# A change to a kernel

A Trainium2 kernel in raw Bass. Each change is traced through the code before it is run; then its result is given, and at the end why.

## The inputs

From the reference program:

~~~python
kernel_name = 'mk_macaron_d2_jaxref_r8_dc19f5'
~~~

The reference program's inputs, by name, type and shape:

~~~text
L0_attn_hidden: float32 [16, 256, 128]
L0_attn_W_in: float32 [1544, 128]
L0_attn_conv_w: float32 [256, 1, 4]
L0_attn_conv_b: float32 [256]
L0_attn_W_dt: float32 [256, 8]
L0_attn_b_dt: float32 [256]
L0_attn_A_log: float32 [8]
L0_attn_D: float32 [8]
L0_attn_W_out: float32 [128, 256]
L0_attn_g_in: float32 [128]
L0_attn_g_out: float32 [256]
L0_ffn_gate_w: float32 [128, 8]
L0_ffn_gate_b: float32 [8]
L0_ffn_w1: float32 [8, 128, 512]
L0_ffn_b1: float32 [8, 512]
L0_ffn_w2: float32 [8, 512, 128]
L0_ffn_b2: float32 [8, 128]
L0_ffn_ln_g: float32 [128]
L0_ffn_ln_b: float32 [128]
L1_attn_w_qkvw: float32 [128, 512]
L1_attn_w_out: float32 [128, 128]
L1_ffn_w_gate: float32 [352, 128]
L1_ffn_w_up: float32 [352, 128]
L1_ffn_w_down: float32 [128, 352]
~~~

## The kernel

This version passes the check below. Parts that the changes do not touch are left out, as marked.

~~~python
import math
import concourse.bass as bass
from concourse import mybir
from contextlib import ExitStack
FP32 = mybir.dt.float32
FP32R = mybir.dt.float32r
BF16 = mybir.dt.bfloat16
INT32 = mybir.dt.int32
ALU = mybir.AluOpType
ACT = mybir.ActivationFunctionType
AX = mybir.AxisListType
ds = bass.ds
P = 128
B, S, D = 16, 256, 128
# ... lines 15 to 19 left out
class Chain:
    def __init__(self, engine, sem, base=0):
        self.engine, self.sem, self.base, self.n = engine, sem, base, 0
    def link(self, ins):
        self.mark(ins)
        self.engine.wait_ge(self.sem, self.base + self.n)
    def mark(self, ins):
        ins.then_inc(self.sem, 1)
        self.n += 1
def stage_tools(nc, ctx, name):
    def sb(what, shape, dt=FP32):
        return ctx.enter_context(nc.sbuf_tensor(f"{name}_{what}", shape, dt))
    def ps(what, shape, dt=FP32):
        return ctx.enter_context(nc.psum_tensor(f"{name}_{what}", shape, dt))
    return sb, ps
def semaphores(nc, stage):
    def sems(names):
        return [nc.alloc_semaphore(name=f"{stage}_{n}") for n in names.split()]
    return sems
def consts(nc, k):
    sb, ps = stage_tools(nc, k.ctx, "const")
    k.x = sb("x", [P, TILES, D])
    k.ident = sb("ident", [P, P])
    k.x_loaded = [k.ctx.enter_context(nc.semaphore(f"x_loaded_{i}")) for i in range(len(X_PIECES))]
    k.ident_ready = k.ctx.enter_context(nc.semaphore("ident_ready"))
    with nc.Block() as block:
        @block.gpsimd
        def _(pool):
            nc.gpsimd.memset(k.ident[:, :], 0.0).then_inc(k.ident_ready, 1)
            pool.wait_ge(k.ident_ready, 1)
            nc.gpsimd.affine_select(out=k.ident[:, :], in_=k.ident[:, :], compare_op=ALU.not_equal, fill=1.0,
                                    base=0, pattern=[[-1, P]], channel_multiplier=1).then_inc(k.ident_ready, 1)
E, F = 8, 512
FC = F // P
TEMP = 0.9
CT = 4
CW = CT * P
# ... lines 57 to 62 left out
NB = FULL + HALF
TAIL = E
REGION = TILES * P // CW + 1
SLOTS = [s for i in range(FULL) for s in ([i, FULL + i // 2] if i % 2 and i // 2 < HALF else [i])]
WIDTH = [CW if s < FULL else HW for s in SLOTS]
# ... lines 68 to 70 left out
HBUFS = 8
# ... lines 72 to 79 left out
ARENA, ARENA_R = 19200, (2 * HBUFS + 4) * CW
PADS = 4
EXTRA = PADS
PAD_ROUNDS = ((EXTRA + E) // PADS - 1, E // PADS - 1)
assert EXTRA * CW >= (E - 1) * HW
class Carver:
    def __init__(self, arena, size):
        self.arena, self.size, self.at = arena, size, 0
    def take(self, *shape):
        count = math.prod(shape)
        flat = self.arena[:, self.at:self.at + count]
        self.at += count
        assert self.at <= self.size
        names = "abcd"[:len(shape)]
        return flat.rearrange(f"p ({' '.join(names)}) -> p {' '.join(names)}", **dict(zip(names, shape)))
def moe_place(nc, k):
    m = Names()
    sems = semaphores(nc, "moe")
# ... lines 98 to 112 left out
    m.gate_in, m.small, m.w1_hi, m.w2_hi, m.pack_ready = sems("gate_in small w1_hi w2_hi pack_ready")
    m.eps_set, m.patterns, m.line_set, m.bias_turned = sems("eps_set patterns line_set bias_turned")
    m.pool_const, m.pad_moved, m.bias_set, m.bias_stored = sems("pool_const pad_moved bias_set bias_stored")
    m.padded = [nc.alloc_semaphore(name=f"moe_padded_{i}") for i in range(PADS)]
# ... lines 117 to 120 left out
    sb, ps = stage_tools(nc, k.stage, "moe")
# ... lines 122 to 124 left out
    m.before, m.ones = sb("before", [P, P]), sb("ones", [P, P])
    m.prefer, m.region, m.index, m.steps, m.order, m.half, m.turn = (
        sb(n, [P, w]) for n, w in (("prefer", E), ("region", E), ("index", E), ("steps", 2 * E), ("order", NB), ("half", HALF), ("turn", TAIL)))
    m.eps = sb("eps", [P, 1])
    m.rows = sb("rows", [E * FC + E, P])
# ... lines 130 to 143 left out
def moe_small_loads(k, act, gate_w, gate_b, b1, b2, ln_g, ln_b):
# ... lines 145 to 147 left out
    act.dma_start(m.ln_g[:, :], ln_g.partition_broadcast(P)).then_inc(m.small, 16)
    act.dma_start(m.ln_b[:, :], ln_b.partition_broadcast(P)).then_inc(m.small, 16)
    act.dma_start(m.rows[0:E * FC, :], b1.rearrange("e (c p) -> (e c) p", p=P)).then_inc(m.small, 16)
    act.dma_start(m.rows[E * FC:, :], b2).then_inc(m.small, 16)
# ... lines 152 to 155 left out
def moe_consts(nc, k, t, ctx):
    m = k.moe
    sb, ps = stage_tools(nc, ctx, "moe_setup")
    tp = t.banks[:, 4, 0:E * FC + E]
    line = sb("line", [P, 5 * E + NB + HALF + TAIL], INT32)
    parts = []
    for to in (m.prefer, m.region, m.index, m.steps, m.order, m.half, m.turn):
        at = parts[-1][1].stop if parts else 0
# ... lines 164 to 186 left out
        for to, where in parts:
            nc.vector.tensor_copy(to[:, :], line[:, where])
    def tensor_late(pe):
        pe.wait_ge(m.small, 4 * 16)
        nc.tensor.transpose(tp, m.rows[:, :], k.ident[0:E * FC + E, 0:E * FC + E]).then_inc(m.bias_turned, 1)
    def vector_late(dve):
        dve.wait_ge(m.small, 4 * 16)
# ... lines 194 to 196 left out
        nc.vector.tensor_copy(m.biases[:, :, 0:FC], tp[:, 0:E * FC].rearrange("p (e c) -> p e c", c=FC)).then_inc(m.bias_set, 1)
        nc.vector.tensor_copy(m.biases[:, :, FC], tp[:, E * FC:]).then_inc(m.bias_set, 1)
    engines.gpsimd, engines.vector, engines.tensor_late, engines.vector_late = gpsimd, vector, tensor_late, vector_late
    return engines
def moe_layer(nc, k, layer, loads=None):
    with ExitStack() as ctx:
        sb, ps = stage_tools(nc, ctx, f"moe{layer}")
        t = Names()
        t.gates = sb("gates", [P, TILES, TOP])
        t.tab = sb("tab", [P, 2 * NB + E], INT32)
        t.w = sb("w", [P, WBUFS, WROW], FP32R)
        t.arena, t.rounded = sb("arena", [P, ARENA]), sb("rounded", [P, ARENA_R], FP32R)
        routing = Carver(t.arena, ARENA)
        t.rows, t.pad, t.xt = routing.take(TOP, TILES, XROW), routing.take(PADS, CT, XROW), routing.take(2, CW)
# ... lines 211 to 216 stand in the diff
        with nc.Block() as block:
            @block.sync
            def _(sp):
                if layer == 0:
                    loads.big(sp)
                route.sync(sp)
                ffn.sync(sp)
                join.sync(sp)
            @block.tensor
            def _(pe):
                route.tensor(pe)
                ffn.tensor(pe)
            @block.scalar
            def _(act):
                if layer == 0:
                    loads.small(act)
                route.scalar(act)
                ffn.scalar(act)
                join.scalar(act)
            @block.vector
            def _(dve):
                if layer == 0:
                    first.vector(dve)
                route.vector(dve)
                ffn.vector(dve)
                join.vector(dve)
            @block.gpsimd
            def _(pool):
                if layer == 0:
                    first.gpsimd(pool)
                route.gpsimd(pool)
                ffn.gpsimd(pool)
                join.gpsimd(pool)
def load_block_weights(m, t, engine, b):
    at = NB + SLOTS[b]
    e = engine.value_load(t.tab[0:1, at:at + 1], min_val=0, max_val=E - 1)
    engine.dma_start(t.w[:, b % WBUFS, :].bitcast(FP32), m.wpack[ds(e, 1)].rearrange("n p w -> (n p) w")).then_inc(m.w_in[b % WBUFS], 16)
def moe_route(nc, k, layer, t, ctx, first):
    m = k.moe
    sb, ps = stage_tools(nc, ctx, f"route{layer}")
    stat, mv = sb("stat", [P, TILES, 6]), sb("mv", [P, TILES, 2])
    sd, rstd, shift = (sb(n, [P, TILES]) for n in ("sd", "rstd", "shift"))
    rows, pad = t.rows, t.pad
# ... lines 260 to 264 left out
    kept, place = sb("kept", [P, 2, CT, E]), sb("place", [P, 2, CT, E])
    part = sb("part", [P, 2, TOP, CT, E])
    step, cum = sb("step", [P, E]), sb("cum", [P, CHUNKS + 1, E])
    where, idx = sb("where", [P, TOP, TILES]), sb("idx", [P, TOP, TILES], INT32)
    count, over, blocks, odd, last, last_odd, gap, at_odd = (sb(n, [P, w]) for n, w in (
        ("count", E), ("over", 2 * E * E), ("blocks", 2 * E), ("odd", E), ("last", E), ("last_odd", E), ("gap", E), ("at_odd", E)))
    beyond, jump, ahead = sb("beyond", [P, NB, E]), sb("jump", [P, NB, E]), sb("ahead", [P, 2, NB])
    row, owner = sb("row", [P, NB]), sb("owner", [P, NB])
    mine, mine_row, mine_of = (sb(n, [P, TAIL, E]) for n in ("mine", "mine_row", "mine_of"))
    taken, odd_row, odd_of, drop = (sb(n, [P, TAIL]) for n in ("taken", "odd_row", "odd_of", "drop"))
# ... lines 275 to 281 stand in the diff
    engines = Names()
    def sync(sp):
        def fill(i, block):
            if i >= PADS:
                sp.wait_ge(m.pad_moved, PAD_ROUNDS[0] * layer + i // PADS)
            sp.dma_start(block.rearrange("(p t) d -> p t d", p=P), pad[:, i % PADS, :, :]).then_inc(m.padded[i % PADS], 16)
        def fill_after(i, e):
            at = sp.value_load(t.tab[0:1, 2 * NB + e:2 * NB + e + 1], min_val=0, max_val=(E * REGION - 1) * CW)
            fill(i, m.xg[ds(at, CW), :])
        extra = EXTRA if layer == 0 else 0
        if layer == 0:
            for e in range(E):
# ... lines 294 to 302 left out
                    sp.dma_start(m.wpack[:, :, BIAS:].rearrange("e p w -> p e w"), m.biases[:, :, :]).then_inc(m.bias_stored, 16)
                if e == 1:
                    for i in range(EXTRA):
# ... lines 306 to 311 stand in the diff
            fill_after(extra + e, e)
        for u in range(RAW):
            sp.wait_ge(m.packed[u], 16 * (E // RAW))
        sp.wait_ge(m.bias_stored, 16)
        for b in range(WBUFS):
            load_block_weights(m, t, sp, b)
        for e in range(PADS, E):
            fill_after(extra + e, e)
# ... lines 320 to 325 stand in the diff
            if c >= 2:
                pe.wait_ge(m.xt_ready, base + c - 1)
            for i in range(CT):
                done = nc.tensor.transpose(tp[:, c % 2, i * P:(i + 1) * P], rows[:, 0, CT * c + i, 0:D], k.ident[:, :])
# ... lines 330 to 338 left out
        def before_me(c):
# ... lines 340 to 345 left out
            for i in range(CT - 1):
                rest = CT - 1 - i
                nc.tensor.matmul(out[:, i + 1:, :], m.ones[:, :],
                                 kept[:, c % 2, i, :].unsqueeze(1).broadcast_to([P, rest, E]), start=False, stop=False)
# ... lines 350 to 365 left out
        pe.wait_ge(m.dve_pos, 4 * (base + CHUNKS - 1) + 2)
        nc.tensor.matmul(tot, m.ones[:, :], cum[:, CHUNKS, :], start=True, stop=True).then_inc(m.total_done, 1)
# ... lines 368 to 373 stand in the diff
            act.wait_ge(m.mv_ready, base + c + 1)
            nc.scalar.activation(sd[:, tiles], mv[:, tiles, 1], ACT.Sqrt, bias=m.eps[:, :]).then_inc(m.sd_ready, 1)
        def normalised(c):
            act.wait_ge(m.rstd_ready, base + c + 1)
            for i in range(CT * c, CT * c + CT):
                done = nc.scalar.activation(rows[:, 0, i, 0:D], k.x[:, i, :], ACT.Identity, scale=rstd[:, i:i + 1],
                                            bias=shift[:, i:i + 1])
            done.then_inc(m.xn_ready, 1)
        def columns(c):
# ... lines 383 to 385 left out
            nc.scalar.activation(xt[:, c % 2, :], tp[:, c % 2, :], ACT.Copy).then_inc(m.xt_ready, 1)
        def second_rows(c):
            tiles = slice(CT * c, CT * c + CT)
            act.wait_ge(m.xn_ready, base + c + 1)
            nc.scalar.activation(rows[:, 1, tiles, 0:D], rows[:, 0, tiles, 0:D], ACT.Copy).then_inc(m.rows_ready, 1)
# ... lines 391 to 419 left out
    def vector(dve):
# ... lines 421 to 431 left out
        def scale(c):
            tiles = slice(CT * c, CT * c + CT)
            dve.wait_ge(m.sd_ready, base + c + 1)
            nc.vector.reciprocal(rstd[:, tiles], sd[:, tiles]).then_inc(m.dve_ln, 1)
# ... lines 436 to 438 left out
        def select(c):
# ... lines 440 to 457 left out
            nc.vector.tensor_tensor(kept[:, u, :, :], one[:, u, 0, :, :], one[:, u, 1, :, :], ALU.add).then_inc(m.kp_ready, 1)
# ... lines 459 to 467 left out
        def positions(c):
# ... lines 469 to 478 left out
            nc.vector.tensor_reduce(where[:, :, tiles], part[:, u, :, :, :], AX.X, ALU.add).then_inc(m.dve_pos, 1)
            dve.wait_ge(m.dve_pos, n + 3)
            nc.vector.tensor_copy(idx[:, :, tiles], where[:, :, tiles]).then_inc(m.idx_ready, 1)
        def weight_lo(e):
# ... lines 483 to 487 left out
            nc.vector.tensor_tensor(m.pack[:, u, W2L:W2L + F], m.raw2[:, u, :, :].rearrange("p c d -> p (c d)"),
                                    hi[:, W2H:W2H + F], ALU.subtract).then_inc(m.pack_ready, 1)
        def next_pads(r):
            done = r + (PAD_ROUNDS[0] + 1) * layer
            for j in range(PADS):
                dve.wait_ge(m.padded[j], 16 * done)
            ids = pad[:, :, :, D].bitcast(INT32)
            nc.vector.tensor_scalar(ids, ids, PADS * CW, None, ALU.add).then_inc(m.pad_moved, 1)
        def tables():
# ... lines 497 to 527 left out
            ch.link(nc.vector.tensor_reduce(taken[:, :], mine[:, :, :], AX.X, ALU.add))
            ch.link(nc.vector.tensor_reduce(odd_row[:, :], mine_row[:, :, :], AX.X, ALU.add))
            ch.link(nc.vector.tensor_reduce(odd_of[:, :], mine_of[:, :, :], AX.X, ALU.add))
            for mix, other in ((row, odd_row), (owner, odd_of)):
                ch.link(nc.vector.tensor_tensor(drop[:, :], taken[:, :], mix[:, NB - TAIL:], ALU.mult))
                ch.link(nc.vector.tensor_tensor(other[:, :], other[:, :], drop[:, :], ALU.subtract))
# ... lines 534 to 537 left out
        def gates():
            n = 2 * layer
            nc.vector.tensor_tensor(dd[:, :], tops[:, 1, :], tops[:, 0, :], ALU.subtract).then_inc(m.dd_ready, 1)
            dve.wait_ge(m.exp_ready, layer + 1)
            nc.vector.tensor_scalar(den[:, :], ex[:, :], 1.0, None, ALU.add).then_inc(m.dve_gate, 1)
            dve.wait_ge(m.dve_gate, n + 1)
# ... lines 544 to 549 stand in the diff
        scale(0)
        moments(1)
        if layer == 0:
            dve.wait_ge(m.gate_in, 32)
        for c in range(CHUNKS):
            if c + 1 < CHUNKS:
                scale(c + 1)
# ... lines 557 to 566 left out
                    next_pads(1)
        tables()
        gates()
# ... lines 570 to 575 stand in the diff
        nc.gpsimd.iota(rows[:, :, :, D].bitcast(INT32), pattern=[[1, TOP], [TOP * P, TILES]], base=0, channel_multiplier=TOP)\
            .then_inc(m.pool_const, 1)
        pool.wait_ge(m.pool_const, 4 * layer + 1)
        nc.gpsimd.iota(pad[:, :, :, D].bitcast(INT32), pattern=[[CW, PADS], [1, CT]],
# ... lines 580 to 584 left out
        for c in range(CHUNKS):
            pool.wait_ge(m.rows_ready, base + c + 1)
            pool.wait_ge(m.idx_ready, base + c + 1)
            for i in range(CT * c, CT * c + CT):
                for j in range(TOP):
                    nc.gpsimd.indirect_dma_start(m.xg[:, :], bass.IndirectOffsetOnAxis(ap=idx[:, j, i:i + 1], axis=0),
                                                 rows[:, j, i, :], None).then_inc(m.scattered, 16)
# ... lines 592 to 596 left out
def moe_blocks(nc, k, layer, t):
    m = k.moe
    carve = Carver(t.arena, ARENA)
# ... lines 600 to 606 left out
    def loaded(b, bufs):
        return 16 * (layer * len(range(b % bufs, NB, bufs)) + b // bufs + 1)
    engines = Names()
    def sync(sp):
        def load_rows(b):
# ... lines 612 to 616 left out
            at = sp.value_load(t.tab[0:1, slot:slot + 1], min_val=0, max_val=(E * REGION + EXTRA) * CW - width)
# ... lines 618 to 628 left out
    def tensor(pe):
        def turn_in(b):
            g = g0 + b
            pe.wait_ge(m.x_in[b % XBUFS], loaded(b, XBUFS))
# ... lines 633 to 645 left out
        def up_part(b, f):
            g, w, u = g0 + b, t.w[:, b % WBUFS, :], b % 2
            s, cols = FC * g + f, slice(0, WIDTH[b])
            bank = up[:, f % UP_BANKS, cols]
            if f == 0:
                pe.wait_ge(m.xtl_ready, g + 1)
                pe.wait_ge(m.w_in[b % WBUFS], loaded(b, WBUFS))
# ... lines 653 to 657 left out
            nc.tensor.matmul(bank, lo, xth[:, u, cols], start=False, stop=True).then_inc(m.up_done, 1)
        def down_part(b, f):
            g, w = g0 + b, t.w[:, b % WBUFS, :]
            cols = slice(0, WIDTH[b])
# ... lines 662 to 684 left out
    def scalar(act):
# ... lines 686 to 691 left out
        def hidden(b, f):
            s = FC * (g0 + b) + f
            cols = slice(0, WIDTH[b])
# ... lines 695 to 721 left out
    def vector(dve):
        def x_lo(b):
            dve.wait_ge(m.xth_ready, g0 + b + 1)
            cols = slice(0, WIDTH[b])
            nc.vector.tensor_tensor(xtl[:, b % 2, cols], tin[:, cols], xth[:, b % 2, cols].bitcast(FP32), ALU.subtract).then_inc(m.xtl_ready, 1)
        def hidden_lo(b, f):
            g, i, cols = g0 + b, (FC * b + f) % HBUFS, slice(0, WIDTH[b])
# ... lines 729 to 733 left out
        def rows(b):
# ... lines 735 to 764 left out
def moe_combine(nc, k, layer, t, ctx):
    m = k.moe
    sb, ps = stage_tools(nc, ctx, f"join{layer}")
    carve = Carver(t.arena, ARENA)
# ... lines 769 to 773 left out
    def loaded(c):
# ... lines 775 to 784 left out
    def scalar(act):
        def weighted(c):
# ... lines 787 to 789 left out
            for i in range(CT):
                done = nc.scalar.activation(part[:, c % 2, i, :], z[:, c % ZBUFS, i, 1, :], ACT.Copy,
                                            scale=t.gates[:, CT * c + i, 1:2])
# ... lines 793 to 813 left out
    def vector(dve):
# ... lines 815 to 831 left out
        def scale(c):
            tiles = slice(CT * c, CT * c + CT)
            dve.wait_ge(m.ysd_ready, base + c + 1)
            nc.vector.reciprocal(rstd[:, tiles], sd[:, tiles]).then_inc(m.dve_fin, 1)
# ... lines 836 to 864 left out
HEADS, STATE, TAPS = 8, 64, 4
INNER = 256
HD = INNER // HEADS
# ... lines 868 to 875 left out
def ssm_place(nc, k):
    m = Names()
    sb, ps = stage_tools(nc, k.stage, "ssm")
# ... lines 879 to 888 left out
    m.neghalf = sb("neghalf", [P, BLK])
    k.ssm = m
def ssm_place_setup(nc, k, carve):
    m = k.ssm
    m.rows, m.wt = carve.take(2 * PAIRS, P), carve.take(2 * PAIRS, P)
    m.rows_dt, m.wo_rows = carve.take(P)[0:HEADS, :], carve.take(INNER)
    m.gi, m.go = carve.take(1), carve.take(KB)
    m.wdt, m.bdt, m.mean = carve.take(KB, HEADS), carve.take(KB), carve.take(KB, HEADS)
# ... lines 897 to 903 stand in the diff
        sp.dma_start(m.rows[:, 2 * j:2 * j + 2, :],
                     k.W_in[row:row + 2 * P, :].rearrange("(a p) d -> p a d", p=P)).then_inc(m.rows_in, 16)
    sp.dma_start(m.rows_dt[:, :], k.W_in[2 * INNER + 2 * HEADS * STATE:, :]).then_inc(m.rows_in, 16)
    sp.dma_start(m.wo_rows[:, :], k.W_out).then_inc(m.rows_in, 16)
SMALL_LOADS = 4 + 3 * KB + HEADS
SETUP_STEPS = 13 + 2 * KB
def ssm_small_loads(k, act, first, step):
    m = k.ssm
    loads = [(m.gi[:, :], k.g_in.unsqueeze(1)), (m.alog[:, :], k.A_log.partition_broadcast(P)),
             (m.cw[:, :, :], k.conv_w.rearrange("(c p) o t -> p c (o t)", p=P)),
             (m.wdt[:, :, :], k.W_dt.rearrange("(c p) r -> p c r", p=P))]
    for c in range(KB):
        part = slice(c * P, (c + 1) * P)
        loads += [(m.cb[:, c:c + 1], k.conv_b[part].unsqueeze(1)), (m.go[:, c:c + 1], k.g_out[part].unsqueeze(1)),
                  (m.bdt[:, c:c + 1], k.dt_bias[part].unsqueeze(1))]
    for h in range(HEADS):
        at = HD * (h % 4)
        loads.append((m.dcol[at:at + HD, h // 4:h // 4 + 1], k.D_skip[h:h + 1].partition_broadcast(HD)))
    assert len(loads) == SMALL_LOADS
    for dst, src in loads[first::step]:
        act.dma_start(dst, src).then_inc(m.small_in, 16)
def ssm_patterns(nc, k, pool):
    m = k.ssm
    for n, (t, v) in enumerate([(m.later32, 1.0), (m.upto, 1.0), (m.masked32, MASKED), (m.ones32, 1.0)]):
        nc.gpsimd.memset(t[:, :], v).then_inc(m.consts, 1)
    nc.gpsimd.memset(m.mean[:, :, :], 1.0 / HD).then_inc(m.consts, 1)
    nc.gpsimd.memset(m.ones[:, :], 1.0)
    nc.gpsimd.memset(m.neghalf[:, :], -0.5)
    pool.wait_ge(m.consts, 5)
# ... lines 933 to 935 left out
    keep(m.later32[:, :], 0, [[-1, P]], 1, ALU.is_gt).then_inc(m.consts, 1)
    keep(m.upto[:, :], 0, [[1, P]], -1, ALU.is_ge).then_inc(m.consts, 1)
    keep(m.masked32[:, :], 0, [[-1, P]], 1, ALU.is_gt).then_inc(m.consts, 1)
    keep(m.mean[:, :, :], 0, [[P, KB], [-HD, HEADS]], 1, ALU.is_ge).then_inc(m.consts, 1)
    pool.wait_ge(m.consts, 9)
    keep(m.mean[:, :, :], HD - 1, [[-P, KB], [HD, HEADS]], -1, ALU.is_ge).then_inc(m.consts, 1)
def ssm_setup_tensor(nc, k, pe, tp):
    m = k.ssm
    tq, tw = tp[:, 3, INNER:INNER + HEADS], tp[:, 3, INNER + HEADS:INNER + 3 * HEADS]
    pe.wait_ge(m.rows_in, 16 * (PAIRS + 2))
# ... lines 946 to 948 left out
        last = nc.tensor.transpose(tp[:, 3, c * P:(c + 1) * P], m.wo_rows[:, c * P:(c + 1) * P], k.ident[:, :])
    last.then_inc(m.turned, 1)
    pe.wait_ge(m.small_in, 16 * SMALL_LOADS)
    pe.wait_ge(m.consts, 10)
# ... lines 953 to 955 left out
        last = nc.tensor.matmul(tw[:, 0:HEADS], m.bdt[:, c:c + 1].broadcast_to([P, P]), m.mean[:, c, :],
                                start=c == 0, stop=c == KB - 1)
    last.then_inc(m.mm_set, 1)
    pe.wait_ge(m.dve_set, 5 + KB)
    nc.tensor.matmul(tw[:, HEADS:2 * HEADS], m.rows_dt[:, :], m.tiny[:, :], start=True, stop=True).then_inc(m.mm_set, 1)
def ssm_setup_scalar(nc, k, act):
    m = k.ssm
    act.wait_ge(m.small_in, 16 * SMALL_LOADS)
    nc.scalar.activation(m.neg_a[:, :], m.alog[:, :], ACT.Exp).then_inc(m.act_set, 1)
def ssm_setup_vector(nc, k, dve, tp):
    m = k.ssm
    tq, tw = tp[:, 3, INNER:INNER + HEADS], tp[:, 3, INNER + HEADS:INNER + 3 * HEADS]
    dve.wait_ge(m.small_in, 16 * SMALL_LOADS)
    dve.wait_ge(m.mm_set, 1)
    ch = Chain(dve, m.dve_set)
    ch.mark(nc.vector.tensor_copy(m.tiny[:, :], tq[0:HEADS, :]))
    ch.mark(nc.vector.tensor_copy(m.b_dt[:, :], tw[:, 0:HEADS]))
    dve.wait_ge(m.turned, 1)
# ... lines 974 to 977 left out
    dve.wait_ge(m.mm_set, 2)
    ch.link(nc.vector.tensor_scalar(m.tiny2[:, :], tw[:, HEADS:2 * HEADS], m.gi[:, :], None, ALU.mult))
    dve.wait_ge(m.consts, 10)
    dve.wait_ge(m.act_set, 1)
# ... lines 982 to 991 left out
def ssm_layer(nc, k):
    m = k.ssm
    with ExitStack() as ctx:
        sb, ps = stage_tools(nc, ctx, "ssm_l")
# ... lines 996 to 999 left out
        v, av, ev, ln, sp, a = (sb(n, [P, BLK, HEADS]) for n in ("v", "av", "ev", "ln", "sp", "a"))
# ... lines 1001 to 1016 left out
        sems = semaphores(nc, "ssm")
        q.pads, q.stats, q.xc_ready, q.sq_ready, q.dvar = sems("pads stats xc_ready sq_ready dvar")
# ... lines 1019 to 1038 left out
        with nc.Block() as block:
            @block.tensor
            def _(pe):
# ... lines 1042 to 1069 left out
                def project_dt(b, u):
                    pe.wait_ge(q.htl_ready, b + 1)
                    pe.wait_ge(q.zs_ready, b)
                    for t in range(BLK):
                        cols = slice(t * P, (t + 1) * P)
                        last = split3(dt_ps[:, t, :], hth[:, u, cols], htl[:, u, cols], m.wdth[:, :], m.wdtl[:, :])
                    last.then_inc(q.dt_psum, 1)
                def transpose_xs(b, u, behind):
# ... lines 1078 to 1080 left out
                    for t in range(BLK):
                        for c in range(KB):
                            at = t * INNER + c * P
# ... lines 1084 to 1106 left out
                def cb_pair(b, u, p):
# ... lines 1108 to 1110 left out
                    for t, cut in ((0, slice(0, S)), (1, slice(S, W_SPAN))):
                        at, to = slice(t * P, (t + 1) * P), slice(t * P, S)
# ... lines 1113 to 1249 left out
            def _(dve):
# ... lines 1251 to 1402 left out
            def _(pool):
# ... lines 1404 to 1446 left out
QB = 16
I = 352
IK = 3
GU_BLOCKS, H_BLOCKS = D // QB, I // QB
SCALE_MIN = 1e-12
EXP_BITS = 0x7F800000
# ... lines 1453 to 1465 stand in the diff
    q.rstd_ready, q.xn_ready, q.xscale, q.xt_ready, q.xq_own = sems("rstd_ready xn_ready xscale xt_ready xq_own")
# ... lines 1467 to 1529 stand in the diff
    with ExitStack() as ctx:
        sb, ps = stage_tools(nc, ctx, f"fp4_{layer}")
# ... lines 1532 to 1537 left out
        sg, h, ht, hr, hq = (sb(n, [P, CT, I]) for n in ("sg", "h", "ht", "hr", "hq"))
        hnb = CT * H_BLOCKS
        hamax, hwide, hscale, hinv = (sb(n, [P, hnb]) for n in ("hamax", "hwide", "hscale", "hinv"))
        hqt = sb("hqt", [P, 2, IK, P])
        xt_ps = ps("xt_ps", [P, CW])
        g_ps, u_ps, ht_ps = (ps(n, [P, 2, 512]) for n in ("g_ps", "u_ps", "ht_ps"))
        o_ps = ps("o_ps", [P, CT, D])
# ... lines 1545 to 1552 left out
        with nc.Block() as block:
            @block.tensor
            def _(pe):
# ... lines 1556 to 1560 left out
                def gate_up(c, u, t):
# ... lines 1562 to 1566 left out
                    nc.tensor.matmul(u_ps[:, t % 2, 0:I], left, m.wu[:, :], start=True, stop=True).then_inc(q.gu_psum, 1)
# ... lines 1568 to 1598 left out
            def _(act):
                def normalised(c):
                    act.wait_ge(q.shift_ready, base + c + 1)
                    act.wait_ge(q.xs_ready, base + c)
                    for t in range(CT):
                        last = nc.scalar.activation(xn[:, t:t + 1, :], k.x[:, ds(CT * c + t, 1), :], ACT.Identity,
                                                    scale=rstd[:, t:t + 1], bias=shift[:, t:t + 1])
# ... lines 1606 to 1618 left out
                def chunk(c, u, first=False, normalise=True, last=False):
                    for t in range(CT):
                        act.wait_ge(q.gu_psum, CT * (base + c) + t + 1)
                        nc.scalar.activation(sg[:, t, :], g_ps[:, t % 2, 0:I], ACT.Silu).then_inc(q.sg_ready, 1)
# ... lines 1623 to 1639 left out
            def _(dve):
                def quotient(ch, src, quot, rounder, amax, wide, inv, nb, between=None):
                    blocks = lambda x: x.rearrange("p (n q) -> p n q", q=QB)
# ... lines 1643 to 1707 left out
            def _(pool):
# ... lines 1709 to 1711 left out
                def scale_x(c):
# ... lines 1713 to 1718 left out
                    blocks = "p t (n q) -> p (t n) q"
                    nc.gpsimd.tensor_tensor(xq[:, :, :].rearrange(blocks, q=QB), xt[:, :, :].rearrange(blocks, q=QB),
                                            xscale[:, :].unsqueeze(2).broadcast_to([P, xnb, QB]), ALU.mult).then_inc(q.xq_ready, 1)
                def scale_h(c, t, first):
# ... lines 1723 to 1731 left out
                    blocks = "p (n q) -> p n q"
# ... lines 1733 to 1746 left out
AH, AR = 16, 16
GROUPS, PAIR = 4, 2
HALF_B = 8
UNITS = GROUPS * B // HALF_B
GW = D
NF = 16
PF = NF // 2
PART = AH * PF * AH
ROW = PF * AH
BATCHES_C = CT * P // S
V0_DVE, V_CUT = 4, 8
WRITES = HALF_B
def attention_layer(nc, k, w_qkvw, w_out, scratch):
    with ExitStack() as ctx:
        sb, ps = stage_tools(nc, ctx, "attn")
        qkvw = sb("qkvw", [P, UNITS, GW, AH])
        wo = sb("wo", [P, D])
        neghalf = sb("neghalf", [P, CT])
        sems = semaphores(nc, "attn")
# ... lines 1766 to 1782 left out
                def _(sp):
                    sp.dma_start(wq[:, :], w_qkvw).then_inc(q.loaded, 16)
                    sp.dma_start(wo[:, :], w_out).then_inc(q.loaded, 16)
                @block.tensor
                def _(pe):
                    with pe.Fori(0, CHUNKS // 2) as i:
                        for u in range(2):
                            pe.wait_ge(q.xn_ready, 2 * i + u + 1)
                            pe.wait_ge(q.xt_copied, 2 * i + u + 1)
                            for t in range(CT):
                                last = nc.tensor.transpose(tp[:, u, t * P:(t + 1) * P], xn[:, u, t, :], k.ident[:, :])
                            last.then_inc(q.t_psum, 1)
                    pe.wait_ge(q.loaded, 32)
                    pe.wait_ge(q.xt_copied, 2 + CHUNKS)
                    for n in range(ALL):
                        half, h = divmod(n, AH)
                        if n >= 4:
                            pe.wait_ge(q.p_dve if n % 2 else q.p_act, (n - 4) // 2 + 1)
                        nc.tensor.matmul(pp[:, n % 4, :], by_h[:, h, half * P:(half + 1) * P], wq[:, :], start=True, stop=True).then_inc(q.p_psum, 1)
# ... lines 1802 to 1808 left out
                def _(act):
                    nc.scalar.sem_inc(q.xt_copied, 2)
                    def squares(c, u):
                        act.wait_ge(q.xc_ready, c + 1)
                        for t in range(CT):
                            last = nc.scalar.activation(sq[:, t, :], xc[:, u, t, :], ACT.Square, accum_out=ss[:, u, t:t + 1])
                        last.then_inc(q.sq_ready, 1)
                    def copy_xt(c, u):
                        act.wait_ge(q.t_psum, c + 1)
                        cols = by_h[:, :, ds(c * BATCHES_C * AR, BATCHES_C * AR)].rearrange("p h (b r) -> p h b r", r=AR)
                        nc.scalar.activation(cols, tp[:, u, :].rearrange("p (b h r) -> p h b r", h=AH, r=AR), ACT.Copy)\
                            .then_inc(q.xt_copied, 1)
                    squares(0, 0)
                    with act.Fori(0, CHUNKS // 2 - 1) as i:
                        for u in range(2):
                            squares(2 * i + u + 1, 1 - u)
                            copy_xt(2 * i + u, u)
                    squares(CHUNKS - 1, 1)
                    copy_xt(CHUNKS - 2, 0)
                    copy_xt(CHUNKS - 1, 1)
                    copy_out(act, lambda o, i: nc.scalar.activation(o, i, ACT.Copy), q.p_act, 0)
                @block.vector
                def _(dve):
                    over = [P, CT, D]
                    def stats(c, u):
                        ch = Chain(dve, q.stats, 2 * c)
                        ch.link(nc.vector.tensor_reduce(tot[:, :], k.x[:, ds(CT * c, CT), :], AX.X, ALU.add))
                        ch.link(nc.vector.tensor_scalar(negmean[:, :], tot[:, :], -1.0 / D, None, ALU.mult))
                        nc.vector.tensor_tensor(xc[:, u, :, :], k.x[:, ds(CT * c, CT), :],
                                                negmean[:, :].unsqueeze(2).broadcast_to(over), ALU.add).then_inc(q.xc_ready, 1)
                    def finish(c, u):
                        dve.wait_ge(q.sq_ready, c + 1)
                        nc.vector.tensor_scalar(var[:, :], ss[:, u, :], 1.0 / D, LN_EPS, ALU.mult, ALU.add).then_inc(q.var_ready, 1)
                    def normalised(c, u):
                        dve.wait_ge(q.rstd_ready, c + 1)
                        dve.wait_ge(q.xt_copied, c + 1)
                        nc.vector.tensor_tensor(xn[:, u, :, :], xc[:, u, :, :], rstd[:, :].unsqueeze(2).broadcast_to(over), ALU.mult)\
                            .then_inc(q.xn_ready, 1)
                    stats(0, 0)
                    with dve.Fori(0, CHUNKS // 2 - 1) as i:
                        for u in range(2):
                            c = 2 * i + u
                            finish(c, u)
                            stats(c + 1, 1 - u)
                            normalised(c, u)
                    for c in (CHUNKS - 2, CHUNKS - 1):
                        finish(c, c % 2)
                        if c == CHUNKS - 2:
                            stats(c + 1, 1)
                        normalised(c, c % 2)
                    copy_out(dve, lambda o, i: nc.vector.tensor_copy(o, i), q.p_dve, 1)
                @block.gpsimd
                def _(pool):
                    nc.gpsimd.memset(neghalf[:, :], -0.5).then_inc(q.consts, 1)
                    pool.wait_ge(q.consts, 1)
                    with pool.Fori(0, CHUNKS // 2) as i:
                        for u in range(2):
                            pool.wait_ge(q.var_ready, 2 * i + u + 1)
                            nc.gpsimd.tensor_tensor(rstd[:, :], var[:, :], neghalf[:, :], ALU.pow).then_inc(q.rstd_ready, 1)
# ... lines 1868 to 1885 left out
        def feature(m, part, kind, j):
            at = kind * NF * PAIR + part * PF * PAIR + j
# ... lines 1888 to 1907 left out
        with nc.Block() as block:
            @block.tensor
            def _(pe):
                def add_up(m, part):
                    n = 2 * m + part
                    pe.wait_ge(s.r_ready, n + 1)
                    pe.wait_ge(s.e_ready, n + 1)
                    for g in range(AH):
                        nc.tensor.matmul(sum_ps[:, part, 0:ROW], k.ident[:, :], e[:, part, g * ROW:(g + 1) * ROW],
                                         start=g == 0, stop=g == AH - 1)
                    pe.wait_ge(s.w0_ready, n + 1)
                    for g in range(AH):
                        if g in (0, V_CUT):
                            pe.wait_ge(s.w_ready, 2 * n + 1 + g // V_CUT)
                        last = nc.tensor.matmul(sum_ps[:, part, ROW:3 * ROW].rearrange("p (j r) -> p j r", r=ROW), k.ident[:, :],
                                                v[:, :, g * ROW:(g + 1) * ROW], start=g == 0, stop=g == AH - 1)
                    last.then_inc(s.sum_psum, 1)
                def project_back(m):
                    pe.wait_ge(s.read, 16 * (m + 1))
                    pe.wait_ge(s.x_done, m)
                    for t in range(CT):
                        last = nc.tensor.transpose(turn[:, t * P:(t + 1) * P], back[:, t, :], k.ident[:, :])
                    last.then_inc(s.bt_psum, 1)
                    pe.wait_ge(s.bt_ready, m + 1)
                    for t in range(CT):
                        last = nc.tensor.matmul(turn[:, t * P:(t + 1) * P], back_t[:, t * P:(t + 1) * P], wo[:, :], start=True, stop=True)
                    last.then_inc(s.o_psum, 1)
                def unit(m, part, behind):
                    if part and behind == 2:
                        project_back(m - 2)
                    if part or behind:
                        add_up(m if part else m - 1, 1 - part)
                unit_loop(pe, unit)
                add_up(UNITS - 1, 1)
                project_back(UNITS - 2)
                project_back(UNITS - 1)
            @block.scalar
            def _(act):
# ... lines 1946 to 1955 left out
                def keep_values(m):
                    at = 2 * NF * PAIR
# ... lines 1958 to 1979 left out
            def _(dve):
# ... lines 1981 to 1986 left out
                def scores(m, part):
# ... lines 1988 to 1993 left out
                    nc.vector.tensor_reduce(top[:, :], here.rearrange("p (g r) -> p r g", r=ROW), AX.X, ALU.max).then_inc(s.top_ready, 1)
                    dve.wait_ge(s.top_ready, n + 1)
                    rows = here.rearrange("p (g r) -> p g r", r=ROW)
# ... lines 1997 to 2004 left out
                def finish(m, part):
# ... lines 2006 to 2010 left out
                    at = part * PF * PAIR
# ... lines 2012 to 2039 left out
            def _(pool):
                def second_product(m, part):
                    nc.gpsimd.tensor_tensor(cube(p1[:, part, :]), as_query(feature(m, part, 0, 1)), as_key(feature(m, part, 1, 1)),
                                            ALU.mult).then_inc(s.p1_ready, 1)
                def second_value(m, part):
                    n = 2 * m + part
                    pool.wait_ge(s.e_ready, n + 1)
                    pool.wait_ge(s.sum_psum, n + 1)
                    for keys in (slice(0, V_CUT), slice(V_CUT, AH)):
                        value_product(nc.gpsimd, 1, part, feature(m, part, 2, 1), keys)
                        value_product(nc.gpsimd, 0, part, feature(m, part, 2, 0), slice(max(V0_DVE, keys.start), keys.stop))\
                            .then_inc(s.w_ready, 1)
                def unit(m, part, behind):
                    second_product(m, part)
                    if part or behind:
                        second_value(m if part else m - 1, 1 - part)
                unit_loop(pool, unit)
                second_value(UNITS - 1, 1)
            @block.sync
            def _(sp):
                written = scratch.rearrange("(n h r) c -> n r h c", h=AH, r=AR)
                rows = scratch.rearrange("(t p four) c -> p t (four c)", p=P, four=4)
                def unit(m, part, behind):
                    if part == 0:
                        return
                    sp.wait_ge(s.r_ready, 2 + 2 * (m + 1))
                    for b in range(HALF_B):
                        sp.dma_start(written[ds(m * HALF_B + b, 1)].rearrange("n r h c -> (n r) h c"),
                                     ow[b * AR:(b + 1) * AR, :, :]).then_inc(s.written, 16)
                    sp.wait_ge(s.written, 16 * WRITES * (m + 1))
                    sp.wait_ge(s.bt_psum, m)
                    sp.dma_start(back[:, :, :], rows[:, ds(CT * m, CT), :]).then_inc(s.read, 16)
                unit_loop(sp, unit)
def macaron(nc, hidden, W_in, conv_w, conv_b, W_dt, b_dt, A_log, D_skip, W_out, g_in, g_out,
            gate_w, gate_b, w1, b1, w2, b2, ln_g, ln_b, w_qkvw, w_out, w_gate, w_up, w_down, out):
    scratch = nc.dram_tensor("scratch", (UNITS * HALF_B * S, NF * PAIR), FP32, kind="Internal").ap()
    as_tiles = "b (h p) d -> p (b h) d"
    k = Names()
    k.hidden_tiles = hidden.rearrange(as_tiles, p=P)
    k.W_in, k.conv_w, k.conv_b, k.W_dt, k.dt_bias, k.A_log, k.D_skip = W_in, conv_w, conv_b, W_dt, b_dt, A_log, D_skip
    k.W_out, k.g_in, k.g_out = W_out, g_in, g_out
# ... lines 2081 to 2087 stand in the diff
            loads = Names()
# ... lines 2089 to 2102 stand in the diff
            def _(sp):
                sp.dma_start(out.rearrange(as_tiles, p=P), k.x[:, :, :]).then_inc(stored, 16)
                sp.wait_ge(stored, 16)
# ... lines 2106 to 2127 left out
~~~

## The check

Each version is built for the chip and then run in the instruction-level simulator with its race detector on. The run must end, and the outputs must be finite and agree with the reference within bounds. A version can fail by a data race, a semaphore race, a deadlock, NaN or inf, wrong values, a read of memory that it has not written, or a refusal by the build. The simulator fills memory that was never written with NaN and refuses most reads of bytes that still belong to an earlier tile.

## Change 1, to the kernel above

~~~diff
--- before.py
+++ after.py
@@ -211,6 +211,8 @@
         if layer == 0:
             moe_place_raw(k, routing, Carver(t.rounded, ARENA_R))
             ssm_place_setup(nc, k, routing)
+        else:
+            fp4_place_setup(nc, k, routing)
         t.banks = ps("banks", [P, 8, CW])
         first = moe_consts(nc, k, t, ctx) if layer == 0 else None
         route, ffn, join = moe_route(nc, k, layer, t, ctx, first), moe_blocks(nc, k, layer, t), moe_combine(nc, k, layer, t, ctx)
@@ -275,7 +277,7 @@
     dd, ex, den = (sb(n, [P, TILES]) for n in ("dd", "ex", "den"))
     tp, lgp, pre = t.banks[:, 0:2, :], t.banks[:, 2, :], t.banks[:, 3, :]
     tot = pre[:, CT * E:CT * E + E]
-    ssm_tp = t.banks[:, 4:8, :]
+    ssm_tp, fp4_tp = t.banks[:, 4:8, :], t.banks[:, 5:8, :]
     base = layer * CHUNKS
     def over_tiles(ap):
         return ap.unsqueeze(2).broadcast_to([P, CT, E])
@@ -306,6 +308,7 @@
                         at = (E * REGION + i) * CW
                         fill(i, m.xg[at:at + CW, :])
         else:
+            fp4_setup_sync(nc, k, sp)
             sp.wait_ge(m.pool_const, 8)
         sp.wait_ge(m.tab_ready, 2 * (layer + 1))
         for e in range(PADS):
@@ -320,6 +323,8 @@
         for j in range(PADS):
             sp.wait_ge(m.padded[j], 16 * (PAD_ROUNDS[0] + 1 if layer == 0 else sum(PAD_ROUNDS) + 2))
         sp.wait_ge(m.scattered, 16 * TOP * TILES * (layer + 1))
+        if layer:
+            sp.wait_ge(k.fp4.kept, 1)
     def tensor(pe):
         def transposes(c):
             pe.wait_ge(m.xn_ready, base + c + 1)
@@ -368,6 +373,8 @@
         if layer == 0:
             pe.wait_ge(m.bias_set, 3)
             ssm_setup_tensor(nc, k, pe, ssm_tp)
+        else:
+            fp4_setup_tensor(nc, k, pe, fp4_tp)
     def scalar(act):
         def deviation(c):
             tiles = slice(CT * c, CT * c + CT)
@@ -544,6 +551,8 @@
             nc.vector.reciprocal(t.gates[:, :, 0], den[:, :]).then_inc(m.dve_gate, 1)
             dve.wait_ge(m.dve_gate, n + 2)
             nc.vector.tensor_tensor(t.gates[:, :, 1], ex[:, :], t.gates[:, :, 0], ALU.mult).then_inc(m.gates_ready, 1)
+        if layer:
+            fp4_setup_pads(nc, k, dve)
         nc.vector.memset(cum[:, 0, :], 0.0).then_inc(m.cum_ready, 1)
         dve.wait_ge(m.cum_ready, layer * (CHUNKS + 1) + 1)
         moments(0)
@@ -570,6 +579,8 @@
         next_pads(PAD_ROUNDS[layer])
         if layer == 0:
             ssm_setup_vector(nc, k, dve, ssm_tp)
+        else:
+            fp4_setup_vector(nc, k, dve, fp4_tp)
     def gpsimd(pool):
         nc.gpsimd.memset(pad[:, :, :, :], 0.0).then_inc(m.pool_const, 1)
         nc.gpsimd.memset(rows[:, :, :, D + 1:], 0.0).then_inc(m.pool_const, 1)
@@ -897,7 +908,8 @@
     m.tiny, m.tiny2, m.alog = carve.take(HEADS)[0:HEADS, :], carve.take(HEADS), carve.take(HEADS)
     m.later32, m.masked32, m.ones32 = carve.take(P), carve.take(P), carve.take(P)
     sems = semaphores(nc, "ssm_setup")
-    m.rows_in, m.small_in, m.consts, m.turned, m.dve_set, m.act_set, m.mm_set = sems("rows small consts tr dve act mm")
+    m.setup_sems = sems("rows small consts tr dve act mm")
+    m.rows_in, m.small_in, m.consts, m.turned, m.dve_set, m.act_set, m.mm_set = m.setup_sems
 def ssm_loads(k, sp):
     m = k.ssm
     for j, row in enumerate(PAIR_ROWS):
@@ -1453,13 +1465,16 @@
 ROUNDER = 1.5 * 2.0 ** 22
 BELOW = 1.0 - 2.0 ** -22
 K_PART = [P, P, I - 2 * P]
-def fp4_setup(nc, k, w_gate, w_up, w_down):
+def fp4_place(nc, k, w_gate, w_up, w_down):
     m = Names()
-    sb, ps = stage_tools(nc, k.stage, "fp4")
+    sb, ps = stage_tools(nc, k.ctx, "fp4")
     m.wg, m.wu = sb("wg", [P, I]), sb("wu", [P, I])
     m.wd = sb("wd", [P, IK, D])
     m.neghalf = sb("neghalf", [P, CT])
     m.below = sb("below", [P, CT * H_BLOCKS])
+    m.w_gate, m.w_up, m.w_down = w_gate, w_up, w_down
+    k.fp4 = m
+def fp4_semaphores(nc, k):
     q = Names()
     sems = semaphores(nc, "fp4")
     q.stats, q.shift_ready, q.var_ready, q.xs_ready, q.hs_ready = sems("stats shift_ready var_ready xs_ready hs_ready")
@@ -1467,63 +1482,64 @@
     q.xq_ready, q.xt_psum, q.xt_copied, q.gu_psum, q.sg_ready = sems("xq_ready xt_psum xt_copied gu_psum sg_ready")
     q.h_ready, q.hscale, q.ht_ready, q.hq_own, q.hq_ready = sems("h_ready hscale ht_ready hq_own hq_ready")
     q.htr_psum, q.ht_copied, q.o_psum, q.x_done = sems("htr_psum ht_copied o_psum x_done")
-    m.sem = q
-    k.fp4 = m
-    with ExitStack() as tmp:
-        sb, ps = stage_tools(nc, tmp, "fp4_setup")
-        cols = 2 * IK * D + I
-        nb = cols // QB
-        w, t, c = sb("w", [P, cols]), sb("t", [P, cols]), sb("c", [P, cols])
-        amax, scale, inv = sb("amax", [P, nb]), sb("scale", [P, nb]), sb("inv", [P, nb])
-        tp = ps("tp", [P, 3, 512])
-        loads = [w[0:K_PART[j], (IK * n + j) * D:(IK * n + j + 1) * D] for n in range(2) for j in range(IK)]
-        sem = {n: nc.alloc_semaphore(name=f"fp4_setup_{n}") for n in ("in", "pads", "dve", "tr")}
-        with nc.Block() as block:
-            @block.sync
-            def _(sp):
-                for i, dst in enumerate(loads):
-                    src, j = (w_gate, w_up)[i // IK], i % IK
-                    sp.dma_start(dst, src[j * P:j * P + K_PART[j], :]).then_inc(sem["in"], 16)
-                sp.dma_start(w[:, 2 * IK * D:], w_down).then_inc(sem["in"], 16)
-            @block.vector
-            def _(dve):
-                for n in range(2):
-                    at = (IK * n + IK - 1) * D
-                    nc.vector.memset(w[K_PART[-1]:P, at:at + D], 0.0).then_inc(sem["pads"], 1)
-                nc.vector.memset(m.neghalf[:, :], -0.5)
-                nc.vector.memset(m.below[:, :], BELOW)
-                dve.wait_ge(sem["pads"], 2)
-                dve.wait_ge(sem["in"], 16 * (2 * IK + 1))
-                ch = Chain(dve, sem["dve"])
-                blocks = lambda x: x[:, :].rearrange("p (n q) -> p n q", q=QB)
-                spread = lambda x: x[:, :].unsqueeze(2).broadcast_to([P, nb, QB])
-                ch.link(nc.vector.tensor_reduce(amax[:, :], blocks(w), AX.X, ALU.max, apply_absolute_value=True))
-                ch.link(nc.vector.tensor_scalar(scale[:, :], amax[:, :], 1.0 / 6.0, SCALE_MIN, ALU.mult, ALU.max))
-                ch.link(nc.vector.reciprocal(inv[:, :], scale[:, :]))
-                ch.link(nc.vector.tensor_scalar(inv[:, :], inv[:, :], BELOW, None, ALU.mult))
-                ch.link(nc.vector.tensor_tensor(blocks(t), blocks(w), spread(inv), ALU.mult))
-                ch.link(nc.vector.tensor_scalar(c[:, :].bitcast(INT32), t[:, :].bitcast(INT32), EXP_BITS, None, ALU.bitwise_and))
-                ch.link(nc.vector.tensor_scalar(c[:, :], c[:, :], 1.0, ROUNDER, ALU.max, ALU.mult))
-                ch.link(nc.vector.tensor_tensor(t[:, :], t[:, :], c[:, :], ALU.add))
-                ch.link(nc.vector.tensor_tensor(t[:, :], t[:, :], c[:, :], ALU.subtract))
-                ch.link(nc.vector.tensor_tensor(blocks(w), blocks(t), spread(scale), ALU.mult))
-                dve.wait_ge(sem["tr"], 1)
-                nc.vector.tensor_copy(m.wg[:, :], tp[:, 0, 0:I])
-                nc.vector.tensor_copy(m.wu[:, :], tp[:, 1, 0:I])
-                for j in range(IK):
-                    n = K_PART[j]
-                    nc.vector.tensor_scalar(m.wd[0:n, j, :], tp[0:n, 2, j * P:(j + 1) * P], 0.5, None, ALU.mult)
-            @block.tensor
-            def _(pe):
-                pe.wait_ge(sem["dve"], 10)
-                for i in range(2 * IK):
-                    j, n = i % IK, K_PART[i % IK]
-                    nc.tensor.transpose(tp[:, i // IK, j * P:j * P + n], w[0:n, i * D:(i + 1) * D], k.ident[0:n, 0:n])
-                for j in range(IK):
-                    n = K_PART[j]
-                    at = 2 * IK * D + j * P
-                    last = nc.tensor.transpose(tp[0:n, 2, j * P:(j + 1) * P], w[:, at:at + n], k.ident[:, :])
-                last.then_inc(sem["tr"], 1)
+    k.fp4.sem = q
+SETUP_COLS = 2 * IK * D + I
+SETUP_NB = SETUP_COLS // QB
+def fp4_place_setup(nc, k, carve):
+    m = k.fp4
+    m.w, m.t, m.c = carve.take(SETUP_COLS), carve.take(SETUP_COLS), carve.take(SETUP_COLS)
+    m.amax, m.scale, m.inv = carve.take(SETUP_NB), carve.take(SETUP_NB), carve.take(SETUP_NB)
+    m.loaded, m.padded, m.chain, m.turned, m.kept = semaphores(nc, "fp4_setup")("loaded padded chain turned kept")
+def fp4_setup_sync(nc, k, sp):
+    m = k.fp4
+    for n, src in enumerate((m.w_gate, m.w_up)):
+        for j in range(IK):
+            at = (IK * n + j) * D
+            sp.dma_start(m.w[0:K_PART[j], at:at + D], src[j * P:j * P + K_PART[j], :]).then_inc(m.loaded, 16)
+    sp.dma_start(m.w[:, 2 * IK * D:], m.w_down).then_inc(m.loaded, 16)
+def fp4_setup_pads(nc, k, dve):
+    m = k.fp4
+    for n in range(2):
+        at = (IK * n + IK - 1) * D
+        nc.vector.memset(m.w[K_PART[-1]:P, at:at + D], 0.0).then_inc(m.padded, 1)
+    nc.vector.memset(m.neghalf[:, :], -0.5)
+    nc.vector.memset(m.below[:, :], BELOW)
+def fp4_setup_vector(nc, k, dve, tp):
+    m = k.fp4
+    w, t, c, scale, inv = m.w, m.t, m.c, m.scale, m.inv
+    dve.wait_ge(m.padded, 2)
+    dve.wait_ge(m.loaded, 16 * (2 * IK + 1))
+    ch = Chain(dve, m.chain)
+    blocks = lambda x: x[:, :].rearrange("p (n q) -> p n q", q=QB)
+    spread = lambda x: x[:, :].unsqueeze(2).broadcast_to([P, SETUP_NB, QB])
+    ch.link(nc.vector.tensor_reduce(m.amax[:, :], blocks(w), AX.X, ALU.max, apply_absolute_value=True))
+    ch.link(nc.vector.tensor_scalar(scale[:, :], m.amax[:, :], 1.0 / 6.0, SCALE_MIN, ALU.mult, ALU.max))
+    ch.link(nc.vector.reciprocal(inv[:, :], scale[:, :]))
+    ch.link(nc.vector.tensor_scalar(inv[:, :], inv[:, :], BELOW, None, ALU.mult))
+    ch.link(nc.vector.tensor_tensor(blocks(t), blocks(w), spread(inv), ALU.mult))
+    ch.link(nc.vector.tensor_scalar(c[:, :].bitcast(INT32), t[:, :].bitcast(INT32), EXP_BITS, None, ALU.bitwise_and))
+    ch.link(nc.vector.tensor_scalar(c[:, :], c[:, :], 1.0, ROUNDER, ALU.max, ALU.mult))
+    ch.link(nc.vector.tensor_tensor(t[:, :], t[:, :], c[:, :], ALU.add))
+    ch.link(nc.vector.tensor_tensor(t[:, :], t[:, :], c[:, :], ALU.subtract))
+    ch.link(nc.vector.tensor_tensor(blocks(w), blocks(t), spread(scale), ALU.mult))
+    dve.wait_ge(m.turned, 1)
+    nc.vector.tensor_copy(m.wg[:, :], tp[:, 0, 0:I])
+    nc.vector.tensor_copy(m.wu[:, :], tp[:, 1, 0:I])
+    for j in range(IK):
+        n = K_PART[j]
+        last = nc.vector.tensor_scalar(m.wd[0:n, j, :], tp[0:n, 2, j * P:(j + 1) * P], 0.5, None, ALU.mult)
+    last.then_inc(m.kept, 1)
+def fp4_setup_tensor(nc, k, pe, tp):
+    m = k.fp4
+    pe.wait_ge(m.chain, 10)
+    for i in range(2 * IK):
+        j, n = i % IK, K_PART[i % IK]
+        nc.tensor.transpose(tp[:, i // IK, j * P:j * P + n], m.w[0:n, i * D:(i + 1) * D], k.ident[0:n, 0:n])
+    for j in range(IK):
+        n = K_PART[j]
+        at = 2 * IK * D + j * P
+        last = nc.tensor.transpose(tp[0:n, 2, j * P:(j + 1) * P], m.w[:, at:at + n], k.ident[:, :])
+    last.then_inc(m.turned, 1)
 def fp4_layer(nc, k, layer):
     m, q = k.fp4, k.fp4.sem
     base = layer * CHUNKS
@@ -2081,7 +2097,8 @@
     with ExitStack() as ctx:
         k.ctx = ctx
         consts(nc, k)
-        with nc.cleanup_on_exit(), ExitStack() as moe_stage:
+        fp4_place(nc, k, w_gate, w_up, w_down)
+        with ExitStack() as moe_stage:
             k.stage = moe_stage
             moe_place(nc, k)
             ssm_place(nc, k)
@@ -2089,14 +2106,14 @@
             loads.big = lambda sp: moe_loads(k, sp, w1, w2)
             loads.small = lambda act: moe_small_loads(k, act, gate_w, gate_b, b1, b2, ln_g, ln_b)
             moe_layer(nc, k, 0, loads)
+            held = nc.snapshot_sems()
             ssm_layer(nc, k)
+            nc.clear_and_free_semaphores(list(nc.allocated_since(held)) + k.ssm.setup_sems)
             moe_layer(nc, k, 1)
-        with ExitStack() as fp4_stage:
-            k.stage = fp4_stage
-            fp4_setup(nc, k, w_gate, w_up, w_down)
-            fp4_layer(nc, k, 0)
-            attention_layer(nc, k, w_qkvw, w_out, scratch)
-            fp4_layer(nc, k, 1)
+        fp4_semaphores(nc, k)
+        fp4_layer(nc, k, 0)
+        attention_layer(nc, k, w_qkvw, w_out, scratch)
+        fp4_layer(nc, k, 1)
         stored = ctx.enter_context(nc.semaphore("stored"))
         with nc.Block() as block:
             @block.sync
~~~

### Trace

1. Hunks in order.
- moe_layer: layer 1 calls `fp4_place_setup` on the `routing` carver, touching `t.arena`.
- moe_route: adds `fp4_tp` = PSUM banks 5 to 7.
- route sync: layer 1 calls `fp4_setup_sync` (7 DMAs), and its end waits for `kept` 1.
- route tensor: layer 1 appends `fp4_setup_tensor`.
- route vector: `fp4_setup_pads` goes before the `cum` memset, `fp4_setup_vector` after the final `next_pads`.
- ssm_place_setup: keeps its seven semaphores in the list `setup_sems`.
- fp4_setup is split into `fp4_place` (persistent tensors), `fp4_semaphores`, and five setup functions.
- macaron: `fp4_place` comes before the MoE stage. `cleanup_on_exit` goes, and the ssm semaphores are cleared and freed between `ssm_layer` and MoE layer 1. `fp4_stage` goes.

2. Arena space. `SETUP_COLS` = 2*3*128 + 352 = 1120 and `SETUP_NB` = 70. The takes sum to 3*1120 + 3*70 = 3570 elements. Before them come rows (2*32*XROW), pad (16*XROW) and xt (1024). XROW is in left-out lines. With 132 the sum is 80*132 + 1024 + 3570 = 15154, under 19200. Overflow would need XROW above 182. Row data needs D, an index word and some padding, so a value near 132 is plausible but not printed. Layer 0 takes the same three pieces plus the raw weights and ssm pieces; the ssm part alone has at least rows_dt, wo_rows, later32, masked32 and ones32 at 128 to 256 each plus 4*PAIRS*128. No printed sign of overflow.

3. SBUF growth. wg and wu take 1408 bytes each, wd 1536, neghalf 16, below 4*22*4 = 352: 4720 bytes now live during the MoE and ssm layers. x is 16384, ident 512, arena 76800 and rounded 40960, which is 134656. `t.w` depends on WBUFS and WROW, and the ssm and MoE stage tensors are in left-out lines. The total cannot be formed; this remains open as a build risk.

4. Loads. For n=0: j=0 writes w[0:128, 0:128], j=1 columns 128:256, j=2 w[0:96, 256:384]. For n=1 the last is w[0:96, 640:768]. The down weight writes w[:, 768:1120], 352 columns. That is 7 DMAs, 112 increments, and the wait is `16 * (2 * IK + 1)` = 112, the full total, so no partial count can satisfy it.

5. Is every byte of w written before the reduce? The pads memset partitions 96:128 at columns 256:384 and 640:768, two increments on `padded`. DVE waits for `padded` 2 and `loaded` 112. Memsets and DMAs are disjoint. All 1120 columns on 128 partitions are covered.

6. Does the early DMA hit memory still in use? `fp4_setup_sync` runs at the start of the layer 1 Block. The arena is a new allocation there, and earlier users were in the ssm Block or layer 0 Block, ended before this Block opens. Within the routing carver, w, t, c, amax, scale and inv follow rows, pad and xt, so pool's row and pad writes and scatters touch other columns.

7. The chain. Links: reduce, scale, reciprocal, BELOW, product, and, max/mult, add, subtract, product = 10. Each is followed by a wait at its own count. The Trainium skill says a same-engine read after write on VectorE needs a semaphore; these waits provide it. PE waits for `chain` 10, which means the final w write is complete. A fresh semaphore starts the chain at base 0.

8. PE writes. i=0..2 goes to bank 5, columns 0:352; i=3..5 to bank 6; j=0..2 to bank 7, with n=96 for the last. Input w[0:96, 256:384] with ident[0:96, 0:96] gives [128, 96]; w[:, 1024:1120] gives [96, 128]. The shapes match. Are banks 5 to 7 otherwise busy in layer 1's routing? `tp` is banks 0:2, `lgp` is 2, `pre` is 3, and bank 4 belonged to `moe_consts`, layer 0 only. No other engine touches 5 to 7 in the printed routing lines.

9. DVE reads of the banks. It waits for `turned` 1, incremented by the last transpose; matmuls complete in program order, so all nine transposes are done. PE writes nothing more there until ffn. The copies write 352 columns to wg and wu, and wd for 128, 128, 96 partitions. PSUM to SBUF on VectorE is legal.

10. Could the expert phase reuse arena or banks 5 to 7 too early? `moe_blocks` makes a new `Carver(t.arena, ARENA)` from offset 0. SP reaches ffn only after `sp.wait_ge(k.fp4.kept, 1)`. `kept` rises on the last DVE instruction of setup, behind the other reads in DVE's strict FIFO. PE's first ffn action, `turn_in`, waits for `x_in`, whose DMA SP issues after that wait. ACT's `hidden` and DVE's `x_lo` descend from those transposes, and DVE is also behind its own setup. Weight loads issued earlier go to `t.w`, a separate tensor. What ffn's gpsimd does first is left out.

11. Deadlock? In layer 1 DVE's last `next_pads(1)` has done = 1 + 3 = 4, wait `padded[j]` 64. SP's fills for e=0..3 supply it after `tab_ready`, before SP reaches `kept`. DVE then needs `loaded` (issued at SP's start) and `turned` (PE after `total_done`, with `chain` 10). PE needs only DVE. SP waits for `kept` last. The graph has no cycle. Layer 0 skips the `kept` wait.

12. DVE's early memsets sit before `cum`; `neghalf` and `below` carry no increment, but their readers are in `fp4_layer`, a later Block. wg, wu and wd are likewise first read there. `fp4_semaphores` sets `k.fp4.sem` before `fp4_layer` reads it, and `fp4_place` sets `k.fp4` before any layer.

13. Removed and added cleanup. The ssm setup semaphores were raised in layer 0: rows_in and small_in by DMAs awaited in full (PAIRS + 2 and SMALL_LOADS), the rest by engine instructions of a Block that has closed. They are cleared after the ssm Block. Does layer 1 use them? Its `else` arms call only fp4 functions. `allocated_since(held)` starts after MoE layer 0, so MoE semaphores, whose layer 1 thresholds accumulate (`pool_const` 8, `2 * (layer + 1)`), keep their values. How the clear orders itself against engines is builder behaviour and not printed.

14. Semaphore count. MoE semaphores are now held through attention, while roughly the ssm set is released. The skill gives 256 per core; the fp4 groups add 5 plus about 24. The MoE list is partly left out, so the total cannot be formed.

15. Weighing. No printed line yields a race, unwritten read or cycle. The riskiest new access is the reuse of banks 5 to 7 by the expert phase, closed by `sp.wait_ge(k.fp4.kept, 1)`. The remaining risks are 4720 more resident bytes and the order of the semaphore clear. The forecast is that the version should pass.

Verdict before the run: it passes the check (chance of passing: 77 in 100).

### Result

The version failed with a semaphore race.

~~~text
SemaphoreRace: SP (I-6960) increments semaphore 198:fp4_setup_loaded from 0 to 16 but is not ordered after Pool (I-6956), which cleared it: on hardware the increment may land before that and be discarded.
~~~

## Trying a fix

The message says that SP's I-6960 raises `fp4_setup_loaded`, semaphore 198, from 0 to 16 with no order after Pool's I-6956, which cleared 198. The added `nc.clear_and_free_semaphores` frees ids before layer 1, and `fp4_place_setup` then takes 198 anew. Pool performs the clear, but `fp4_setup_sync` issues its DMAs before SP waits for anything from Pool. `fp4_setup_pads` has the same slip: DVE raises `padded` with no earlier wait on Pool. One repair is to put both engines behind the clear. Pool raises `pool_const` in layer 1 after it in program order, and `moe` semaphores are not cleared. SP's existing wait for 8 need only come first; DVE needs the same wait. `chain`, `turned` and `kept` follow from these, and no extra semaphore is held during `ssm_layer`.

~~~diff
--- before.py
+++ after.py
@@ -309,6 +309,6 @@
                         fill(i, m.xg[at:at + CW, :])
         else:
+            sp.wait_ge(m.pool_const, 8)
             fp4_setup_sync(nc, k, sp)
-            sp.wait_ge(m.pool_const, 8)
         sp.wait_ge(m.tab_ready, 2 * (layer + 1))
         for e in range(PADS):
@@ -553,4 +553,5 @@
             nc.vector.tensor_tensor(t.gates[:, :, 1], ex[:, :], t.gates[:, :, 0], ALU.mult).then_inc(m.gates_ready, 1)
         if layer:
+            dve.wait_ge(m.pool_const, 8)
             fp4_setup_pads(nc, k, dve)
         nc.vector.memset(cum[:, 0, :], 0.0).then_inc(m.cum_ready, 1)
~~~

Count 8 needs Pool's layer 1 increments, which follow its clear, so the first increments of `loaded` and `padded` come after it; the rest of the setup depends on these. Pool's printed opening waits only on itself, so the new DVE wait should close no cycle. No space or semaphore is added. Left-out Pool lines, and `fp4_semaphores` reusing cleared ids after the layer 1 Block, remain as risks. A pass is likely. Chance of passing: 82 in 100.

The patched version passed the check.

The run confirms that the two hunks together cure the fault; neither was tested alone, and the patched version was not run on a chip. By the printed `4 * layer + 1`, count 5 would likely do before the first increments, so 8 asks for more order there than needed; SP's pad fills already stood behind 8. The loads and DVE's opening work in layer 1 now wait for Pool's increments of `pool_const`. "with no earlier wait on Pool" rests partly on left-out lines of `vector`.

## Why change 1 failed

The message gives the rule: an increment of a recycled semaphore must be ordered after its clear. Before the change, the printed lines allocated nothing between `ssm_layer` and layer 1, and `fp4_setup` followed the exit of `cleanup_on_exit`. A run on a chip could fail: the Trainium skill, page "Trainium Architecture — The Big Picture", says engines synchronize only through semaphores. With an increment discarded, `loaded` stays short of 112, DVE never raises `kept` and SP stalls.

The trace in hindsight. Step 13 held the place. It asked "Does layer 1 use them?" and answered by Python name, that the `else` arms "call only fp4 functions". The word `free` means that the numbers can be handed out again, and the next printed allocation is in `fp4_place_setup`. The step then set the clear's ordering aside as "builder behaviour and not printed", although the printed code shows no wait on SP between that call and its first DMA.

Step 7's "A fresh semaphore starts the chain at base 0" was unchecked, since all five were allocated after the free. Step 4 showed that 112 is the full total, but not that all 112 increments survive. Step 11's acyclic graph likewise assumed no lost increment. Step 15's "No printed line yields a race" was false, although it listed the order of the clear among the remaining risks.

`padded` probably had the same exposure, and the patched version puts it behind `pool_const` too; the message names only `fp4_setup_loaded`. The recount of 4720 bytes and the wait value 64 holds, and so does 15154 elements for the assumed XROW of 132.

To carry over. When a change clears and frees semaphores midway through a kernel, list each semaphore allocated afterwards and find what orders every increment of it, DMA completions included, after the clear. Compare semaphore numbers, not names.
